# A change to a kernel

A Trainium2 kernel in Tile. Each change is traced through the code before it is run; then its result is given, and at the end why.

## The inputs

From the reference program:

~~~python
kernel_name = 'mk_adj_preln_d1_adj_256_f98fdc'
def setup_inputs(seed: int = 0):
    np.random.seed(seed)
    _w = jnp.asarray
    def _rec_inputs():
        import jax
        import jax.numpy as jnp
        _gk = jax.random.key(seed)
        x = -0.0005207 + 1.001 * jax.random.normal(jax.random.fold_in(_gk, 1), (3327, 256), jnp.float32)
        _a = jax.random.bernoulli(jax.random.fold_in(_gk, 2), 0.00120228, (3327, 3327))
        _a = jnp.logical_or(_a, jnp.eye(3327, dtype=bool))
        _af = _a.astype(jnp.float32)
        _af = _af * jax.random.uniform(jax.random.fold_in(_gk, 3), (3327, 3327), jnp.float32, 0.05, 1)
        adj = _af
        return x, adj
    x, adj = _rec_inputs()
    def _L0_gnn_setup():
        import jax, jax.numpy as jnp
        import numpy as np
        D_IN = 256
        D_ATTN = 64
        STEPS = 2
        TOP_P = 0.9
        TAU = 1.0
        LN_EPS = 1e-05
        N_NODES = 8192
        def _top_p_attention(X, W1, W2, W3):
            q = X @ W1.T @ W2.T
            k = X @ W3.T
            logits = q @ k.T / TAU
            probs = jax.nn.softmax(logits, axis=-1)
            idx = jnp.argsort(-probs, axis=-1)
            sp = jnp.take_along_axis(probs, idx, axis=-1)
            cs = jnp.cumsum(sp, axis=-1)
            keep_sorted = cs - sp < TOP_P
            rows = jnp.arange(probs.shape[0])[:, None]
            mask = jnp.zeros(probs.shape, dtype=bool).at[rows, idx].set(keep_sorted)
            A = probs * mask
            return A / jnp.maximum(A.sum(-1, keepdims=True), 1e-12)
        key = jax.random.key(seed)
        ks = jax.random.split(key, 8)
        N, d, da, steps = (N_NODES, D_IN, D_ATTN, STEPS)
        X = jax.random.normal(ks[0], (N, d), dtype=jnp.float32)
        S = jax.random.uniform(ks[1], (N, N), dtype=jnp.float32)
        W1 = jax.random.normal(ks[2], (da, d), dtype=jnp.float32) / np.sqrt(d)
        W2 = jax.random.normal(ks[3], (da, da), dtype=jnp.float32) / np.sqrt(da)
        W3 = jax.random.normal(ks[4], (da, d), dtype=jnp.float32) / np.sqrt(d)
        U1 = jax.random.normal(ks[5], (steps, d, d), dtype=jnp.float32) / np.sqrt(d)
        U2 = jax.random.normal(ks[6], (steps, d, d), dtype=jnp.float32) / np.sqrt(d)
        ln_g = jnp.ones((d,), dtype=jnp.float32)
        ln_b = jnp.zeros((d,), dtype=jnp.float32)
        return {'X': X, 'S': S, 'W1': W1, 'W2': W2, 'W3': W3, 'U1': U1, 'U2': U2, 'ln_g': ln_g, 'ln_b': ln_b}
    _L0_gnn_all = _L0_gnn_setup()
    _L0_gnn_in = {k: v for k, v in _L0_gnn_all.items() if k in ('W1', 'W2', 'W3', 'U1', 'U2', 'ln_g', 'ln_b', )}
    del _L0_gnn_all
    return {
        "x": x,
        "adj": adj,
        "L0_gnn_W1": _L0_gnn_in["W1"],
        "L0_gnn_W2": _L0_gnn_in["W2"],
        "L0_gnn_W3": _L0_gnn_in["W3"],
        "L0_gnn_U1": _L0_gnn_in["U1"],
        "L0_gnn_U2": _L0_gnn_in["U2"],
        "L0_gnn_ln_g": _L0_gnn_in["ln_g"],
        "L0_gnn_ln_b": _L0_gnn_in["ln_b"],
    }
~~~

## The kernel

This version passes the check below. Parts that the changes do not touch are left out, as marked.

~~~python
import math
from contextlib import ExitStack
import concourse.bass as bass
import concourse.tile as tile
from concourse import mybir
from concourse.masks import make_identity
from concourse._compat import with_exitstack
F32 = mybir.dt.float32
I32 = mybir.dt.int32
I16 = mybir.dt.int16
U8 = mybir.dt.uint8
AF = mybir.ActivationFunctionType
ALU = mybir.AluOpType
AX = mybir.AxisListType
PSUM = bass.MemoryType.PSUM
P = 128
N = 3327
D = 256
DA = 64
NT = (N + P - 1) // P
# ... lines 21 to 42 left out
):
    nc = tc.nc
    const = ctx.enter_context(tc.tile_pool(name="const", bufs=1))
    nodes = ctx.enter_context(tc.tile_pool(name="nodes", bufs=1))
    epool = ctx.enter_context(tc.tile_pool(name="e", bufs=4))
    scan = ctx.enter_context(tc.tile_pool(name="scan", bufs=1))
    adjp = ctx.enter_context(tc.tile_pool(name="adjp", bufs=2))
    tpool = ctx.enter_context(tc.tile_pool(name="tpool", bufs=2))
    row = ctx.enter_context(tc.tile_pool(name="row", bufs=2))
    small = ctx.enter_context(tc.tile_pool(name="small", bufs=4))
    ps_l = ctx.enter_context(tc.tile_pool(name="ps_l", bufs=2, space=PSUM))
    ps_t = ctx.enter_context(tc.tile_pool(name="ps_t", bufs=2, space=PSUM))
    ps_a = ctx.enter_context(tc.tile_pool(name="ps_a", bufs=1, space=PSUM))
    ps_r = ctx.enter_context(tc.tile_pool(name="ps_r", bufs=1, space=PSUM))
    ps_m = ctx.enter_context(tc.tile_pool(name="ps_m", bufs=2, space=PSUM))
# ... lines 58 to 97 left out
    def transposed(rows):
# ... lines 99 to 101 left out
        xT = row.tile([P, ND, P], F32, tag="xT", name="xT", bufs=4)
        nc.scalar.copy(xT, pt[:, :ND, :])
        return xT
    def weights(xa, t, z):
        xT = transposed(xa[:, t, :D])
# ... lines 107 to 109 left out
        q1 = row.tile([DA, P], F32, tag="q1", name="q1")
        nc.scalar.copy(q1, pq[:DA, :P])
        pq2 = ps_m.tile([P, D], F32, tag="pm", name="pq2")
        nc.tensor.matmul(pq2[:DA, :P], w2, q1, start=True, stop=True)
        qT = row.tile([DA, P], F32, tag="qT", name="qT")
        nc.scalar.copy(qT, pq2[:DA, :P])
        e = epool.tile([P, NP], F32, tag="e", name="e")
        for j in range(0, NP, 512):
# ... lines 118 to 120 left out
            nc.scalar.copy(e[:, j : j + w], pl[:, :w])
# ... lines 122 to 173 left out
    def attend(e, xa, dst):
        pa = ps_a.tile([P, D + 1], F32, tag="pa", name="pa")
        for j0 in range(0, NT, 4):
# ... lines 177 to 181 left out
            nc.scalar.copy(eT[:, :w, :], pt[:, :w, :])
            for j in range(w):
                nc.tensor.matmul(pa, eT[:, j, :], xa[:, j0 + j, :],
                                 start=j0 + j == 0, stop=j0 + j == NT - 1)
        ra = small.tile([P, 1], F32, tag="ra", name="ra")
        nc.vector.reciprocal(ra, pa[:, D : D + 1])
        nc.scalar.mul(dst, pa[:, :D], ra)
    def diffuse(xf, t, w, dst):
        pr = ps_r.tile([P, D + 1], F32, tag="pr", name="pr")
        half = NT // 2
        for h in range(2):
            at = adjp.tile([P, half, P], F32, tag="at", name="at")
            nc.sync.dma_start(at, adj[t, :, h * half : (h + 1) * half, :])
            for j in range(half):
                jj = h * half + j
                nc.tensor.matmul(pr[:, :w], at[:, j, :], xf[:, jj, :w],
                                 start=jj == 0, stop=jj == NT - 1)
        if w > D:
            rs = small.tile([P, 1], F32, tag="rs", name="rs")
            nc.vector.tensor_scalar(rs, pr[:, D : D + 1], 1.0, None, ALU.add)
            nc.vector.reciprocal(rrs[:, t : t + 1], rs)
        nc.vector.tensor_tensor(dst, pr[:, :D], xf[:, t, :D], ALU.add)
        nc.gpsimd.tensor_scalar(dst, dst, rrs[:, t : t + 1], None, ALU.mult)
# ... lines 205 to 208 left out
    def finish(t, xf2, xa2):
# ... lines 210 to 215 left out
        pz = ps_m.tile([P, D], F32, tag="pm", name="pz")
        for i, (xT, u, n) in enumerate(parts):
            for c in range(ND):
                nc.tensor.matmul(pz, xT[:, c, :], u[:, n, c, :],
                                 start=i == 0 and c == 0, stop=i == 3 and c == ND - 1)
        y = row.tile([P, D], F32, tag="y", name="y")
        nc.vector.tensor_tensor(y, pz, x0[:, t, :D], ALU.add)
        xr = row.tile([P, D], F32, tag="xr", name="xr")
# ... lines 224 to 232 left out
    for step in range(2):
        xa = (x0, xa1)[step]
        xf = (x0, xf1)[step]
        for t in range(NT):
            xT = transposed(xa[:, t, :D])
# ... lines 238 to 241 left out
            nc.scalar.copy(kT[:, t * P : (t + 1) * P], pk[:DA, :P])
        def start(g):
            z = small.tile([P, 2], F32, tag="z", name="z")
            return z, [weights(xa, t, z[:, i : i + 1]) for i, t in enumerate(groups[g])]
        ready = start(0)
        for g, ts in enumerate(groups):
# ... lines 248 to 251 left out
            for t in ts:
                if step == 0:
                    diffuse(xf, t, D + 1, xf1[:, t, :])
                else:
                    xf2s.append(row.tile([P, D], F32, tag="xf2", name="xf2"))
                    diffuse(xf, t, D, xf2s[-1])
            nucleus(es, z)
            for i, t in enumerate(ts):
                if step == 0:
                    attend(es[i], xa, xa1[:, t, :D])
                else:
                    xa2 = row.tile([P, D], F32, tag="xa2", name="xa2")
                    attend(es[i], xa, xa2)
                    finish(t, xf2s[i], xa2)
import itertools
# ... lines 267 to 273 left out
TOPK = 8 * max(ROUNDS)
# ... lines 275 to 291 left out
def guess_graph_layer(ctx, tc, x, adj, w1t, w2t, w3t, u1t, u2t, ln_g, ln_b, out, flag):
    nc = tc.nc
    const = ctx.enter_context(tc.tile_pool(name="const", bufs=1))
    nodes = ctx.enter_context(tc.tile_pool(name="nodes", bufs=1))
    scan = ctx.enter_context(tc.tile_pool(name="scan", bufs=1))
    adjp = ctx.enter_context(tc.tile_pool(name="adjp", bufs=3))
    tpool = ctx.enter_context(tc.tile_pool(name="tpool", bufs=3))
    row = ctx.enter_context(tc.tile_pool(name="row", bufs=1))
    dram = ctx.enter_context(tc.tile_pool(name="dram", bufs=1, space=bass.MemoryType.DRAM))
    small = ctx.enter_context(tc.tile_pool(name="small", bufs=4))
    ps_l = ctx.enter_context(tc.tile_pool(name="ps_l", bufs=2, space=PSUM))
    ps_t = ctx.enter_context(tc.tile_pool(name="ps_t", bufs=2, space=PSUM))
    ps_a = ctx.enter_context(tc.tile_pool(name="ps_a", bufs=1, space=PSUM))
    ps_r = ctx.enter_context(tc.tile_pool(name="ps_r", bufs=1, space=PSUM))
    V, G, S, PE = nc.vector, nc.gpsimd, nc.scalar, nc.tensor
    rows_of = lambda t: min(P, N - t * P)
    valid = lambda t: 0 <= t < NT
    S.preload_act_table_set("natural_log_exp_and_others")
    x0 = nodes.tile([P, NT, D], F32, tag="x0", name="x0")
    xw = nodes.tile([P, NT, D], F32, tag="xw", name="xw")
    both = nodes.tile([P, 2, HALF, P], F32, tag="both", name="both")
    after = nodes.tile([P, HALF, P], F32, tag="after", name="after")
# ... lines 314 to 357 left out
    gsum = const.tile([DA, DA + 1], F32, tag="gsum", name="gsum")
    G.memset(gsum, 0.0)
# ... lines 360 to 381 left out
    bb = const.tile([P, TOPK + 1], F32, tag="bb", name="bb")
    G.memset(bb[:, 0:1], 0.0)
# ... lines 384 to 395 left out
    def transposed(rows, pt=None, xT=None):
# ... lines 397 to 402 left out
        S.copy(xT, pt[:, :ND, :])
        return xT
    def prep(xT, t):
        j, h = divmod(t, 2)
        pk = ps_t.tile([P, 4, P], F32, tag="pt", name="pk")
        for c in range(ND):
            PE.matmul(pk[:, 0, :], wk[:, c, h * DA : h * DA + P], xT[:, c, :], start=c == 0, stop=c == ND - 1)
        if t in COUNTED:
            for c in range(ND):
                PE.matmul(pk[:, 1, :DA], xT[:, c, :], wk[:, c, :DA], start=c == 0, stop=c == ND - 1)
        kp = (low, high)[h]
        kr = krs[:, t // 2 % 2, :]
        if t in COUNTED:
            S.copy(kr[:, :DA], pk[:, 1, :DA])
        S.copy(after[kp, j, :], pk[kp, 0, :])
        S.copy(query_of(t), pk[query_at(t), 0, :])
        if t not in COUNTED:
            return
        yield
        pg = ps_t.tile([P, 4, P], F32, tag="pt", name="pg")
        PE.matmul(pg[:DA, 0, : DA + 1], kr[:, :DA], kr, start=True, stop=True)
        gt = small.tile([DA, DA + 1], F32, tag="gt", name="gt", bufs=2)
        S.copy(gt, pg[:DA, 0, : DA + 1])
        G.tensor_tensor(gsum, gsum, gt, ALU.add)
    def moments(step, gram):
        gs = small.tile([DA, DA + 1], F32, tag="gs", name="gs", bufs=1)
        n = sum(rows_of(t) for t in COUNTED)
        V.tensor_scalar(gs, gram, 1.0 / n, None, ALU.mult)
        pq = ps_t.tile([P, 4, P], F32, tag="pt", name="pq")
        PE.matmul(pq[:, 0, : DA + 1], w2x[:DA, :], gs, start=True, stop=True)
        V.tensor_copy(qm[:, step, :DA], w2d[:, :DA])
        V.tensor_copy(qm[:, step, DA : DA + 1], pq[:, 0, DA : DA + 1])
        V.tensor_copy(qm[:, step, DA + 1 : 2 * DA + 1], pq[:, 0, :DA])
        V.tensor_scalar(qm[:, step, 2 * DA + 1 :], pq[:, 0, DA : DA + 1], -1.0, None, ALU.mult)
    def project(step, t, queries=True, law=True):
        qp = query_at(t)
        pq = ps_t.tile([P, 4, P], F32, tag="pt", name="pq")
        pm = pq[:, 1:3, :].rearrange("p a b -> p (a b)")[:, : 2 * DA + 2]
        qT = ms = None
        if queries:
            PE.matmul(pq[:, 0, :], w2d[qp, :], query_of(t), start=True, stop=True)
        if law:
            PE.matmul(pm, query_of(t), qm[qp, step, :], start=True, stop=True)
        if queries:
            qT = tpool.tile([P, P], F32, tag="qT", name="qT", bufs=3)
            S.copy(qT, pq[:, 0, :])
        if not law:
            return qT, ms
        mq = small.tile([P, 2 * DA + 2], F32, tag="mq", name="mq", bufs=2)
        S.copy(mq, pm)
        yield
        ms = small.tile([P, 9], F32, tag="ms", name="ms")
        col = lambda k: ms[:, k : k + 1]
        V.scalar_tensor_tensor(mq[:, : DA + 1], mq[:, : DA + 1], 1.0, mq[:, DA + 1 :], ALU.mult, ALU.mult,
                               accum_out=col(1))
        minus = mq[:, 2 * DA + 1 :]
        G.tensor_tensor(col(2), col(1), half[:, 1:2], ALU.pow)
        G.tensor_scalar(ms[:, 3:7], of_s, col(2), 1.0e-4, ALU.mult, ALU.add)
        G.tensor_scalar(col(7), col(1), 0.5, minus, ALU.mult, ALU.subtract)
        G.tensor_scalar(col(7), col(7), 0.25, LNY - 0.25 * math.log(0.1 / N), ALU.mult, ALU.add)
        G.tensor_scalar(col(8), col(1), minus, col(4), ALU.subtract, ALU.add)
        return qT, col
    def laws(ts):
        at = lambda k, a, b: law[:, k, a:b]
        few_of = [ts[h::2][n : n + 3] for n in range(0, len(ts), 3) for h in range(2)]
        for few in filter(len, few_of):
            pq = ps_t.tile([P, 4, P], F32, tag="pt", name="pq")
            pm = pq.rearrange("p a b -> p (a b)")[:, : 3 * (2 * DA + 2)].rearrange("p (t n) -> p t n", t=3)
            for k, t in enumerate(few):
                PE.matmul(pm[:, k, :], query_of(t), qm[query_at(t), 1, :], start=True, stop=True)
            wide = scan.tile([P, NP], F32, tag="w", name="wide")
            mq = wide[:, : 3 * (2 * DA + 2)].rearrange("p (t n) -> p t n", t=3)
            V.tensor_copy(mq[:, : len(few)], pm[:, : len(few)])
            V.tensor_copy(law[:, 2, few[0] : few[-1] + 1 : 2], mq[:, : len(few), DA])
            for k, t in enumerate(few):
                V.scalar_tensor_tensor(mq[:, k, : DA + 1], mq[:, k, : DA + 1], 1.0, mq[:, k, DA + 1 :],
                                       ALU.mult, ALU.mult, accum_out=at(1, t, t + 1))
            yield
        a, b = ts[0], ts[-1] + 1
        s, var, m = (at(k, a, b) for k in range(3))
        S.activation(s, var, AF.Ln, bias=con(7))
        S.activation(s, s, AF.Exp, scale=0.5)
        for k, c in ((3, SQG[0]), (4, SQG[2]), (5, -SQK[0]), (6, -SQK[2])):
            G.tensor_scalar(at(k, a, b), s, c, 1.0e-4, ALU.mult, ALU.add)
        G.tensor_tensor(at(4, a, b), at(4, a, b), var, ALU.add)
        G.tensor_tensor(at(4, a, b), at(4, a, b), m, ALU.add)
        G.tensor_scalar(m, m, 0.25, LNY - 0.25 * math.log(0.1 / N), ALU.mult, ALU.add)
        G.tensor_scalar(var, var, 0.125, None, ALU.mult)
        G.tensor_tensor(var, var, m, ALU.add)
    def law_of(t):
        return lambda k: law[:, {7: 1, 8: 4}.get(k, k), t : t + 1]
    def weights(step, t, live, known=True):
        r = dict(Z=rec[:, step, 3, t : t + 1])
        qT, r["ms"] = yield from project(step, t, law=known and not step)
        if known and step:
            r["ms"] = law_of(t)
        yield
        r["ms"] = r["ms"] or early.get(t)
        r["e"] = e = es[(2, 3, 0, 1, 4, 5)[t % 6] if step else t % 4]
        r["za"] = za = small.tile([P, CUT + 1], F32, tag="za", name="za")
        live[step, t] = r
        w = HALF * P
        wd = w // CUT
        for n in range(CUT):
# ... lines 507 to 513 left out
            if n < CUT - 1:
                S.activation(e.rearrange("p (a n) -> p a n", a=2)[:, :, c : c + wd], pl[:, :, :wd],
                             AF.Exp, accum_out=za[:, n : n + 1])
                yield
# ... lines 518 to 521 left out
    def guessed(r, g):
        r["col"] = col = lambda k: g[:, k : k + 1]
        ms = r["ms"]
        S.activation(r["za"], r["za"], AF.Copy, accum_out=r["Z"])
        S.activation(col(0), r["Z"], AF.Ln)
        S.activation(col(2), col(0), AF.Relu, scale=-0.25, bias=ms(7))
        S.activation(col(2), col(2), AF.Exp, scale=-1.0, bias=con(6))
        S.activation(col(3), col(2), AF.Square, bias=con(3))
        S.activation(col(9), col(3), AF.Exp, scale=ms(3), bias=ms(8))
# ... lines 531 to 535 left out
        S.activation(ja, e, f, bias=guess, scale=sign, accum_out=total)
    def measured_once(r):
        e, ms = r["e"], r["ms"]
        col = guessed(r, small.tile([P, 17], F32, tag="g", name="g"))
        S.activation(col(4), col(2), AF.Square, bias=con(4))
        S.activation(col(11), col(4), AF.Identity, scale=ms(5), bias=ms(6))
        S.activation(col(1), col(0), AF.Exp, scale=-1.0, bias=con(5))
# ... lines 543 to 546 left out
        yield
        oa = small.tile([P, 3], F32, tag="oa", name="oa")
        through(e, AF.Relu, col(9), -1.0, oa[:, 0:1])
        yield
        through(e, AF.Sign, col(9), -1.0, oa[:, 1:2])
        yield
        S.activation(col(3), oa[:, 0:1], AF.Identity, scale=-1.0, bias=col(8))
        S.activation(col(4), oa[:, 1:2], AF.Relu, scale=col(7), bias=col(3))
        S.activation(col(6), col(4), AF.Ln, scale=col(1), bias=con(2))
        S.activation(col(3), col(4), AF.Square, scale=col(1), bias=con(1))
        S.activation(col(3), col(3), AF.Ln, scale=0.5, bias=col(10))
        S.activation(col(3), col(3), AF.Identity, scale=-1.0, bias=col(6))
        S.activation(col(3), col(3), AF.Exp, scale=col(11))
        yield
# ... lines 561 to 565 left out
    def measured_twice(r):
        e, ms = r["e"], r["ms"]
        col = guessed(r, small.tile([P, 18], F32, tag="g", name="g"))
        S.activation(col(1), col(0), AF.Exp, scale=-1.0, bias=con(5))
        S.activation(col(11), col(2), AF.Square, bias=con(4))
        G.tensor_scalar(col(11), col(11), ms(5), ms(6), ALU.mult, ALU.add)
        G.tensor_scalar(col(5), col(1), OFFSET[1], None, ALU.mult)
        yield
        oa = small.tile([P, 3], F32, tag="oa", name="oa")
        through(e, AF.Relu, col(9), -1.0, oa[:, 0:1])
        yield
        through(e, AF.Sign, col(9), -1.0, oa[:, 1:2])
        yield
        V.tensor_scalar(col(3), oa[:, 1:2], float(NP), col(9), ALU.add, ALU.mult)
        V.tensor_scalar(col(4), col(3), 0.5, oa[:, 0:1], ALU.mult, ALU.subtract)
        S.activation(col(6), col(4), AF.Ln, scale=col(1), bias=con(2))
        S.activation(col(6), col(6), AF.Exp, scale=col(11))
        S.activation(col(13), col(6), AF.Copy, scale=col(9))
# ... lines 584 to 586 left out
        yield
        through(e, AF.Sign, col(13), -1.0, oa[:, 2:3])
        yield
# ... lines 590 to 594 left out
        S.activation(col(2), d1, AF.Abs, scale=col(1), bias=con(1))
        S.activation(col(2), col(2), AF.Ln, scale=0.2, bias=col(10))
        S.activation(col(3), d1, AF.Ln, scale=col(1), bias=con(2))
        S.activation(col(2), col(2), AF.Identity, scale=-1.0, bias=col(3))
# ... lines 599 to 602 left out
        yield
        S.activation(col(3), col(2), AF.Exp, scale=col(11))
        yield
# ... lines 606 to 609 left out
    def settle(step, t, r):
        e, col, Z = r["e"], r["col"], r["Z"]
        n = 8 * ROUNDS[step]
        d2 = small.tile([P, 1], F32, tag="d2", name="d2")
        need = small.tile([P, 1], F32, tag="need", name="need")
        w = scan.tile([P, NP], F32, tag="w", name="w")
        V.scalar_tensor_tensor(w, e, col(16), e, ALU.is_lt, ALU.mult, accum_out=d2)
        V.tensor_scalar(need, Z, -0.1, d2, ALU.mult, ALU.add)
        yield
        cand = small.tile([P, NSEG * 8], F32, tag="cand", name="cand", bufs=1)
        for s in range(NSEG):
            V.max(cand[:, 8 * s : 8 * s + 8], w[:, s * SEG : min(NP, (s + 1) * SEG)])
            if s in (NSEG // 2 - 1, NSEG - 1):
                yield
        at = lambda k: rec[:, step, k, t : t + 1]
        V.tensor_reduce(at(0), cand.rearrange("p (s k) -> p s k", k=8)[:, :, 7], AX.X, ALU.max)
        for k in range(ROUNDS[step]):
            b8 = bb[:, 1 + 8 * k : 9 + 8 * k]
            V.max(b8, cand)
            if k < ROUNDS[step] - 1:
                V.match_replace(cand, b8, cand, 0.0)
            if k == 2:
                yield
        b = bb[:, 1 : n + 1]
        cum = small.tile([P, TOPK], F32, tag="cum", name="cum", bufs=1)
        V.tensor_tensor_scan(cum[:, :n], bb[:, :n], bb[:, :n], 0.0, ALU.add, ALU.max)
        dr = small.tile([P, TOPK], F32, tag="dr", name="dr", bufs=1)
        V.tensor_scalar(dr[:, :n], cum[:, :n], need, None, ALU.is_ge)
        V.scalar_tensor_tensor(cum[:, :n], dr[:, :n], BIG, b, ALU.mult, ALU.add)
        V.tensor_reduce(at(1), cum[:, :n], AX.X, ALU.min)
        yield
        r["ra"] = ra = small.tile([P, 1], F32, tag="ra", name="ra")
        if t in (0, NT - 1):
            rb = small.tile([P, 1], F32, tag="rb", name="rb", bufs=1)
            for a, b_, r_ in ((0, FIRST, ra), (FIRST, NP, rb)):
                V.scalar_tensor_tensor(e[:, a:b_], e[:, a:b_], at(1), e[:, a:b_], ALU.is_ge, ALU.mult, accum_out=r_)
            V.tensor_tensor(ra, ra, rb, ALU.add)
        else:
            V.scalar_tensor_tensor(e, e, at(1), e, ALU.is_ge, ALU.mult, accum_out=ra)
        V.reciprocal(ra, ra)
        yield
        V.tensor_tensor(cum[:, :n], dr[:, :n], b, ALU.mult)
        V.tensor_reduce(at(2), cum[:, :n], AX.X, ALU.max)
    def prove(step):
        v8, t, tn, Z = (rec[:, step, k, :] for k in range(4))
        ok = small.tile([P, NT], F32, tag="cum", name="ok", bufs=1)
        o2 = small.tile([P, NT], F32, tag="dr", name="o2", bufs=1)
        V.tensor_tensor(ok, v8, t, ALU.is_lt)
        V.tensor_tensor(o2, tn, t, ALU.is_lt)
        V.tensor_tensor(ok, ok, o2, ALU.mult)
        for a, c, op in ((tn, 0.0, ALU.is_gt), (t, 0.5 * BIG, ALU.is_lt),
                         (Z, 1.0e-30, ALU.is_gt), (Z, BIG, ALU.is_lt)):
            V.scalar_tensor_tensor(ok, a, c, ok, op, ALU.mult)
        V.tensor_scalar(ok, ok, 0.5, None, ALU.is_lt)
        n = N - (NT - 1) * P
        f = small.tile([P, 1], F32, tag="f", name="f")
        V.tensor_reduce(f, ok[:, : NT - 1], AX.X, ALU.add)
        V.tensor_tensor(fl, fl, f, ALU.add)
        V.tensor_tensor(fl[:n], fl[:n], ok[:n, NT - 1 :], ALU.add)
        if step == 0:
            V.tensor_scalar(ok, lists[:, :, LIST - 1], 0.0, None, ALU.is_gt)
            V.tensor_tensor(o2, lists[:, :, LIST], over, ALU.add)
            V.scalar_tensor_tensor(ok, o2, float(P), ok, ALU.is_gt, ALU.add)
            V.tensor_reduce(f, ok, AX.X, ALU.add)
            V.tensor_tensor(fl, fl, f, ALU.add)
    class Sums:
        def __init__(self, step, live, xa, ahead):
            self.step, self.live, self.xa, self.ahead = step, live, xa, ahead
            self.turned, self.eT, self.out = 0, {}, {}
        def turn(self, g, made):
            while self.turned <= min(g + self.ahead, PARTS * (made + 1) - 1):
                t, k = divmod(self.turned, PARTS)
                e, j0 = self.live[self.step, t]["e"], 4 * k
                w = min(4, NT - j0)
                pt = ps_t.tile([P, 4, P], F32, tag="pt", name="pt")
                for j in range(w):
                    PE.transpose(pt[:, j, :], e[:, (j0 + j) * P : (j0 + j + 1) * P], ident)
                eT = tpool.tile([P, 4, P], F32, tag="eT", name="eT", bufs=3)
                S.copy(eT[:, :w, :], pt[:, :w, :])
                self.eT[self.turned] = eT
                self.turned += 1
        def sum(self, g):
# ... lines 692 to 697 stand in the diff
                PE.matmul(self.pa, eT[:, c - 4 * k, :], self.xa[:, j, :], start=c == 0, stop=c == NT - 1)
            if k < PARTS - 1:
# ... lines 700 to 709 stand in the diff
        for t in range(NT):
            fm = small.tile([P, NT], F32, tag="fm", name="fm", bufs=2)
            size = HALF if t < HALVES else AD
            for j0 in range(0, NT, size):
                n = min(size, NT - j0)
                at = (roomy[(2 * t + j0 // HALF) % 4] if t < HALVES else
                      adjp.tile([P, AD, P], F32, tag="at", name="at", bufs=2))
                nc.sync.dma_start(at[:, :n], adj[t, :, j0 : j0 + n, :])
                V.tensor_reduce(fm[:, j0 : j0 + n], at[:, :n], AX.X, ALU.max, apply_absolute_value=True)
                if j0 + n < NT:
                    yield
            V.scalar_tensor_tensor(fm, fm, 0.0, back, ALU.is_gt, ALU.mult)
            V.memset(fm[:, t : t + 1], 0.0)
            ls = lists[:, t, :]
            V.max(ls[:, :8], fm)
            V.match_replace(fm, ls[:, :8], fm, 0.0)
            V.max(ls[:, 8:LIST], fm)
            G.tensor_scalar(index[:, t, :DIRECT], ls[:, :DIRECT], -1.0, float(NONE), ALU.mult, ALU.add)
            of = small.tile([P, LIST], F32, tag="of", name="of", bufs=2)
            V.tensor_scalar(of[:, DIRECT:], ls[:, DIRECT:LIST], 0.0, None, ALU.is_gt, ALU.add,
                            accum_out=over[:, t : t + 1])
            done.append(t)
            yield
    def packed(t):
        assert t in done
        ls, ov = lists[:, t, :], over[:, t : t + 1]
        pb = ps_t.tile([P, 4, P], F32, tag="pt", name="pb")
        PE.matmul(pb[:, 0, :1], upto, ov, start=True, stop=True)
        S.copy(ls[:, LIST:], pb[:, 0, :1])
        yield
        ohs[t] = oh = small.tile([P, P], F32, tag="oh", name="oh", bufs=2)
        V.tensor_scalar(oh, place, ov, ls[:, LIST:], ALU.subtract, ALU.is_lt)
        V.scalar_tensor_tensor(oh, place, ls[:, LIST:], oh, ALU.is_ge, ALU.mult)
    def gathered(t):
        oh = ohs.pop(t)
        ls, n = lists[:, t, :], LIST - DIRECT
        po = ps_t.tile([P, 4, P], F32, tag="pt", name="po")
        PE.matmul(po[:, 0, : n + 1], oh, ls[:, DIRECT:], start=True, stop=True)
        lo = small.tile([P, n], F32, tag="lo", name="lo", bufs=2)
        S.copy(lo, po[:, 0, :n])
        nth = small.tile([P, 1], F32, tag="nth", name="nth")
        S.activation(nth, po[:, 0, n : n + 1], AF.Identity, scale=-1.0, bias=part)
        yield
        of = small.tile([P, LIST], F32, tag="of", name="of", bufs=2)
        V.scalar_tensor_tensor(of[:, :n], place[:, :n], nth, lo, ALU.is_equal, ALU.mult, accum_out=nth)
        G.tensor_scalar(index[:, t, DIRECT:], nth, -1.0, float(NONE), ALU.mult, ALU.add)
        ac = adjp.tile([P, KT, P], F32, tag="ac", name="ac", bufs=2)
        nc.sync.dma_start(ac[:, KT - 1, :], adj[t, :, t, :])
        acs[t] = ac
        G.tensor_tensor(ac[:, KT - 1, :], ac[:, KT - 1, :], ident, ALU.add)
        rows = adj.rearrange("t p j r -> (t p j) r")
        for k in range(KT - 1):
            G.indirect_dma_start(out=ac[:, k, :], out_offset=None, in_=rows,
                                 in_offset=bass.IndirectOffsetOnAxis(ap=index[:, t, k : k + 1], axis=0),
                                 element_offset=t * P * NT * P)
        run(fetched(bx, t, D + 1))
    def fetched(table, t, w):
        xgs[t] = xg = adjp.tile([P, KT - 1, D + 1], F32, tag="xg", name="xg", bufs=2)
        rows = table.rearrange("p j d -> (p j) d")
        for k in range(KT - 1):
            G.indirect_dma_start(out=xg[:, k, :w], out_offset=None, in_=rows,
                                 in_offset=bass.IndirectOffsetOnAxis(ap=index[:, t, k : k + 1], axis=0))
            yield
    def diffuse(ac, xg, own, w):
        pr = ps_r.tile([P, 2 * D], F32, tag="pr", name="pr")
        for k in range(KT):
            PE.matmul(pr[:, :w], ac[:, k, :], own if k == KT - 1 else xg[:, k, :w],
                      start=k == 0, stop=k == KT - 1)
            if k < KT - 1:
                yield
        return pr
# ... lines 781 to 796 stand in the diff
        mv = spread_of(y)
        yield
        xr = row.tile([P, D], F32, tag="xr", name="xr", bufs=1)
        nc.sync.dma_start(xr, x[t * P : (t + 1) * P])
        rstd = inverse(mv)
        nm = small.tile([P, 1], F32, tag="nm", name="nm")
        G.tensor_scalar(nm, mv[:, 0:1], rstd, -1.0, ALU.mult, ALU.mult)
        yield
        if t == NT - 1:
            G.tensor_tensor(xr, xr, bet, ALU.add)
            V.scalar_tensor_tensor(y, y, mv[:, 0:1], gam, ALU.subtract, ALU.mult)
            V.scalar_tensor_tensor(y, y, rstd, xr, ALU.mult, ALU.add)
        else:
            S.activation(y, y, AF.Identity, bias=nm, scale=rstd)
            G.tensor_tensor(y, y, gam, ALU.mult)
            G.tensor_tensor(xr, xr, bet, ALU.add)
            G.tensor_tensor(y, y, xr, ALU.add)
        h = min(P, N - t * P)
        nc.sync.dma_start(out[t * P : t * P + h], y[:h])
    def proof():
        prove(1)
        yield
        pf = ps_t.tile([P, 4, P], F32, tag="pt", name="pf")
        PE.matmul(pf[:1, 0, :1], fl, ones, start=True, stop=True)
        V.tensor_copy(flag, pf[:1, 0, :1])
    live, ohs, acs, xgs, done, early = {}, {}, {}, {}, [], {}
    none = iter(())
    def run(work, n=99):
        for _ in range(n):
            next(work, None)
    def returned(work):
        while True:
            try:
                next(work)
            except StopIteration as end:
                return end.value[1]
    hT = xw.rearrange("p t (c r) -> p t c r", r=P)
    def products():
        for t in range(NT):
            pool, tag = ((ps_r, "pr"), (ps_a, "pa"))[t % 2]
            pz = pool.tile([P, 2 * D], F32, tag=tag, name="pz")
            for c in range(ND):
                PE.matmul(pz, hT[:, t, c, :], u1[:, c].rearrange("p n d -> p (n d)"),
                          start=c == 0, stop=c == ND - 1)
            u = uh[:, t % 4, :]
            (V.tensor_copy if t < MADE and t % 2 or t >= MADE and t % 3 == 0 else S.copy)(u[:, : 2 * D], pz)
            nc.sync.dma_start(ax[t], u[:, :D])
            nc.sync.dma_start(bx[:, t, :], u[:, D:])
            yield
    wide = scan.tile([P, NP], F32, tag="w", name="wide")
    roomy = [e[:, k * HALF * P : (k + 1) * HALF * P].rearrange("p (j r) -> p j r", r=P)
             for e in (wide, es[2]) for k in range(2)]
    lister, product = listed(), products()
    begun = [weights(0, t, live, False) for t in range(3)]
    pgram = ps_a.tile([P, 2 * D], F32, tag="pa", name="pgram")
    scaled, turned, made = {}, {}, {}
    for q in range(HALF + 5):
        if 0 <= q - 3 < HALF:
            k, pk = q - 3, made.pop(q - 3)
            V.tensor_copy(both[:, :, k, :], pk[:, :2, :])
            if 2 * k in COUNTED:
                V.tensor_copy(krs[:, k % 2, :DA], pk[:, 2, :DA])
        if q < HALF:
            mv = small.tile([P, 2, 2], F32, tag="mv2", name="mv2", bufs=2)
            rn = small.tile([P, 2, 2], F32, tag="rn2", name="rn2", bufs=3)
            for h in range(2):
                st = small.tile([P, 6], F32, tag="bn", name="st")
                V.bn_stats(st, x0[:, 2 * q + h, :])
                V.bn_aggr(mv[:, h, :], st)
            G.tensor_scalar(rn[:, 0, :], mv[:, :, 1], LN_EPS, None, ALU.add)
            G.tensor_tensor(rn[:, 0, :], rn[:, 0, :], half[:, 0::3], ALU.pow)
            G.tensor_tensor(rn[:, 1, :], mv[:, :, 0], rn[:, 0, :], ALU.mult)
            G.tensor_scalar(rn[:, 1, :], rn[:, 1, :], -1.0, None, ALU.mult)
            scaled[q] = rn
        if q >= 5:
            run(lister, 1)
        if 0 <= q - 2 < HALF:
            k, pt = q - 2, turned.pop(q - 2)
            S.copy(hT[:, 2 * k : 2 * k + 2].rearrange("p t c r -> p (t c) r"), pt)
            pk = ps_t.tile([P, 4, P], F32, tag="pt", name="pk")
            for h in range(2):
                for c in range(ND):
                    PE.matmul(pk[:, h, :], wk[:, c, h * DA : h * DA + P], hT[:, 2 * k + h, c, :],
                              start=c == 0, stop=c == ND - 1)
            if 2 * k in COUNTED:
                for c in range(ND):
                    PE.matmul(pk[:, 2, :DA], hT[:, 2 * k, c, :], wk[:, c, :DA], start=c == 0, stop=c == ND - 1)
            made[k] = pk
        if 0 <= q - 1 < HALF:
            k, rn = q - 1, scaled.pop(q - 1)
            pt = ps_t.tile([P, 4, P], F32, tag="pt", name="pt")
            for h in range(2):
                t = 2 * k + h
                S.activation(x0[:, t, :], x0[:, t, :], AF.Relu, bias=rn[:, 1, h : h + 1], scale=rn[:, 0, h : h + 1])
                for c in range(ND):
                    PE.transpose(pt[:, 2 * h + c, :], x0[:, t, c * P : (c + 1) * P], ident)
            turned[k] = pt
        if 0 <= q - 4 < HALF and 2 * (q - 4) in COUNTED:
            k = q - 4
            kr = krs[:, k % 2, :]
            PE.matmul(pgram[:DA, : DA + 1], kr[:, :DA], kr, start=2 * k == COUNTED[0], stop=2 * k == COUNTED[-1])
        if q == 6:
            run(begun[0], 1)
        if q in (8, 11, 14):
            run(begun[0], 1)
        if q in (9, 12):
            run(begun[q // 3 - 2], 1)
        if q == 5:
            for n in range(2):
                nc.sync.dma_start(u1[:, :, n], u1t[n].rearrange("(c p) e -> p c e", p=P))
        if q == 10:
            pw = ps_t.tile([P, 4, P], F32, tag="pt", name="pw")
            PE.transpose(pw[:, 0, :], w2d, ident)
            S.copy(w2x, pw[:, 0, :])
    moments(0, pgram[:DA, : DA + 1])
    for k in range(3):
        early[k] = returned(project(0, k, queries=False))
    live[0, 0]["ms"] = early[0]
    run(begun[0])
    run(packed(0))
    for n in range(2):
# ... lines 918 to 923 stand in the diff
        nc.sync.dma_start(*((own[:, :D], vx[:, t, :]) if step else (own, bx[:, t, :])))
        s1 = row.tile([P, D], F32, tag="s1", name="s1", bufs=4)
        nc.sync.dma_start(s1, (sx if step else ax)[t])
        a, w = acs.pop(t), D + 1 - step
        pr = yield from diffuse(a, xgs.pop(t), own[:, :w], w)
        if step == 0:
            nc.sync.dma_start(cx[t], a.rearrange("p k r -> p (k r)"))
        yield
        if step == 0:
            V.reciprocal(rr, pr[:, D : D + 1])
        V.scalar_tensor_tensor(s1, pr[:, :D], rr, s1, ALU.mult, ALU.add)
        if step == 0:
            nc.sync.dma_start(vx[:, t, :], s1)
        else:
            live["f", t] = s1
    def refetch(t):
        acs[t] = adjp.tile([P, KT, P], F32, tag="ac", name="ac", bufs=2)
        nc.sync.dma_start(acs[t].rearrange("p k r -> p (k r)"), cx[t])
        yield from fetched(vx, t, D)
    PLAN = (("mdsssa", "mcdsssa", "edawwp", "msda", "mpdea", "gdwwq", "emgq"),
# ... lines 944 to 950 stand in the diff
    fetching = itertools.chain(*(refetch(t) for t in range(NT)))
    LATE = (1, 4)
    BLOCKS = ({}, {1: (0, 1), 2: ()})
    trace, begin = nc.cur_bb.bb.instructions, len(nc.cur_bb.bb.instructions)
    work = dict(m=none, d=none, f=none)
    later = {}
    ordered = []
    for step in range(2):
        sums = Sums(step, live, xw if step else x0, AHEAD[step])
        for i in range(-1, NT + 2):
            if step == 0 and i == NT - 3:
                begun = [weights(1, t, live, False) for t in range(3)]
            if step == 1 and i == -1:
                ordered.append(len(trace))
            if step == 1 and i == -1:
                run(begun[0])
                prove(0)
                for e in es[4:]:
                    G.memset(e[:, N:NP], 0.0)
            work.update(
                n=work["m"],
# ... lines 972 to 995 stand in the diff
                work["b"] = itertools.islice(product, MADE if i else NT)
            for k in range(PARTS):
                g = PARTS * (i - 1) + k - LATE[step]
# ... lines 999 to 1005 stand in the diff
                for n in BLOCKS[step].get(k, (0,)) if summing else ():
                    ended = sums.sum(g + n)
                    if ended and step == 0:
                        live["r", ended[0]] = ended[1]
                    elif ended:
                        work["f"] = finish(ended[0], live.pop(("f", ended[0])), *ended[1])
            if step == 1 and i == -1:
                run(work["m"])
            if step == 0 and i == -1:
                G.memset(es[2][:, N:NP], 0.0)
            if step and i < 1:
# ... lines 1017 to 1026 stand in the diff
        for one_, next_ in zip(queue, queue[1:]):
            tc.add_manual_dep(next_, one_.name, IN_ORDER, reason="order of the text")
@with_exitstack
def tile_graph_layer(ctx, tc, *args):
    keep = ctx.enter_context(tc.tile_pool(name="keep", bufs=1))
    flag = keep.tile([1, 1], I32, tag="flag", name="flag")
    guess_graph_layer(tc, *args, flag)
    failed = tc.nc.values_load(flag[0:1, 0:1], min_val=0, max_val=1 << 20)
    with tc.If(failed > 0):
        search_graph_layer(tc, *args)
def kernel(x, adj, L0_gnn_W1, L0_gnn_W2, L0_gnn_W3, L0_gnn_U1, L0_gnn_U2, L0_gnn_ln_g, L0_gnn_ln_b):
    import numpy as np
    import concourse.bacc as bacc
    from concourse.bass_utils import run_bass_kernel_spmd
    xp = np.zeros((NP, D), np.float32)
    xp[:N] = np.asarray(x)
    ap = np.zeros((NP, NP), np.float32)
    ap[:N, :N] = np.asarray(adj)
    given = {
        "x": xp,
        "adj": ap.reshape(NT, P, NT, P).transpose(0, 3, 2, 1),
        "w1t": np.asarray(L0_gnn_W1).T,
        "w2t": np.asarray(L0_gnn_W2).T,
        "w3t": np.asarray(L0_gnn_W3).T,
        "u1t": np.asarray(L0_gnn_U1).transpose(0, 2, 1),
        "u2t": np.asarray(L0_gnn_U2).transpose(0, 2, 1),
        "ln_g": np.asarray(L0_gnn_ln_g).reshape(1, D),
        "ln_b": np.asarray(L0_gnn_ln_b).reshape(1, D),
    }
    nc = bacc.Bacc("TRN2", target_bir_lowering=False, num_devices=1)
    arrays, args = {}, []
    for name, a in given.items():
        a = np.ascontiguousarray(a)
        arrays[f"in_{name}"] = a
        args.append(nc.dram_tensor(f"in_{name}", a.shape, mybir.dt.from_np(a.dtype), kind="ExternalInput").ap())
    args.append(nc.dram_tensor("out_0", (N, D), F32, kind="ExternalOutput").ap())
    with tile.TileContext(nc) as tc:
        tile_graph_layer(tc, *args)
    r = run_bass_kernel_spmd(nc, [arrays], core_ids=[0])
    return r.results[0]["out_0"]
~~~

## The check

Each version is built for the chip and then run in the instruction-level simulator with its race detector on. The run must end, and the outputs must be finite and agree with the reference within bounds. A version can fail by a data race, a semaphore race, a deadlock, NaN or inf, wrong values, a read of memory that it has not written, or a refusal by the build. The simulator fills memory that was never written with NaN and refuses most reads of bytes that still belong to an earlier tile. Tile gives a tile its slot at its first write; tiles of one tag take their slots in the order in which the code first writes them, while other ready work may be reordered; a deadlock over slots is found when the kernel is built.

## Change 1, to the kernel above

~~~diff
--- before.py
+++ after.py
@@ -692,6 +692,10 @@
             t, k = divmod(g, PARTS)
             if k == 0:
                 self.pa = ps_a.tile([P, 2 * D], F32, tag="pa", name="pa")[:, :D]
+                if not self.step:
+                    self.dst = row.tile([P, D], F32, tag="xa", name="xa", bufs=2)
+                    if rows_of(t) < P:
+                        V.memset(self.dst, 0.0)
             eT = self.eT.pop(g)
             for c in range(4 * k, min(4 * k + 4, NT)):
                 j = c % HALF * 2 + c // HALF
@@ -700,10 +704,7 @@
                 return None
             if self.step:
                 return t, (self.pa, self.live.pop((self.step, t))["ra"])
-            n = rows_of(t)
-            dst = row.tile([P, D], F32, tag="xa", name="xa", bufs=2)
-            if n < P:
-                V.memset(dst, 0.0)
+            n, dst = rows_of(t), self.dst
             S.activation(dst[:n], self.pa[:n], AF.Copy, scale=self.live.pop((self.step, t))["ra"][:n])
             return t, dst
     def listed():
@@ -781,16 +782,21 @@
     def first_end(t):
         aT = transposed(live.pop(("r", t)))
         yield
+        if t == NT - 1:
+            yield from prep(aT, t)
+            yield
         pz = ps_r.tile([P, 2 * D], F32, tag="pr", name="pz")
         for c in range(ND):
             PE.matmul(pz, aT[:, c, :], u2[:, c].rearrange("p n d -> p (n d)"), start=c == 0, stop=c == ND - 1)
-        S.copy(xw[:, t, :], pz[:, D:])
+        copy = V.tensor_copy if t == NT - 1 else S.copy
+        copy(xw[:, t, :], pz[:, D:])
         sv = row.tile([P, D], F32, tag="sv", name="sv", bufs=2)
-        S.copy(sv, pz[:, :D])
+        copy(sv, pz[:, :D])
         G.tensor_tensor(sv, sv, x0[:, t, :], ALU.add)
         nc.sync.dma_start(sx[t], sv)
-        yield
-        yield from prep(aT, t)
+        if t < NT - 1:
+            yield
+            yield from prep(aT, t)
     def finish(t, y, pa, ra):
         V.scalar_tensor_tensor(y, pa, ra, y, ALU.mult, ALU.add)
         yield
@@ -918,6 +924,13 @@
         nc.sync.dma_start(u2[:, :, n], u2t[n].rearrange("(c p) e -> p c e", p=P))
     nc.sync.dma_start(gam, ln_g.to_broadcast([P, D]))
     nc.sync.dma_start(bet, ln_b.to_broadcast([P, D]))
+    def foreseen():
+        moments(1, gsum)
+        for t in range(3):
+            yield
+            early[t] = returned(project(1, t, queries=False))
+            if (1, t) in live:
+                live[1, t]["ms"] = early[t]
     def spread(step, t):
         rr = rrs[:, t : t + 1]
         own = row.tile([P, D + 1], F32, tag="own", name="own", bufs=2)
@@ -944,7 +957,10 @@
             ("llcmss", "lnms", "lwwnfd", "lcmdsssggggg", "fsmwqdf", "llmdf", "lmwd"))
     LAST = {NT - 1: ("cfss", "cn", "nd", "sss", "fdddddsf", "f", ""), NT: ("c", "", "", "ff", "ff", "fv", "f"),
             NT + 1: ("fv", "f", "", "", "f", "f", "f")}
-    OPEN = {-1: ("llcmss", "lnms", "lwwnfd", "lcmdsssggggg", "fmgswqdf", "llmdf", "lmwfdm"),
+    END = {NT - 1: ("mdsss", "mcdsss", "edwwp", "msd", "mpde", "gdwwq", "emgql"),
+           NT: ("l", "cl", "el", "", "e", "", "e"),
+           NT + 1: ("", "ee", "ssw", "ess", "sssss", "ssss", "")}
+    OPEN = {-1: ("llcmss", "lnms", "lnfd", "lcmdsssggggg", "fmgsqdf", "llmwdf", "lmwfdm"),
             0: ("cmssggg", "nms", "wwnfd", "cmdsss", "fsmgwqdf", "mdf", "mwd"),
             1: ("cmss", "nms", "wwnfd", "cmdsssggggg", "fsmwqdf", "mgdf", "mwd")}
     OPEN[2] = OPEN[3] = OPEN[1]
@@ -972,24 +988,30 @@
                 c=work["d"],
                 d=settle(step, i, live[step, i]) if valid(i) else none,
                 m=measured(step, live[step, i + 1]) if valid(i + 1) else none,
-                s=spread(step, i - 2 + 2 * step) if valid(i - 2 + 2 * step) else none,
+                s=(itertools.chain(spread(0, NT - 2), spread(0, NT - 1)) if step == 0 and i == NT + 1 else
+                   spread(step, i - 2 + 2 * step) if valid(i - 2 + 2 * step) and (step or i < NT) else none),
                 w=later.pop((step, i + 2), none),
                 e=first_end(i - 2) if step == 0 and valid(i - 2) else none,
                 a=itertools.islice(lister, 9 if i else 3) if step == 0 else none,
                 p=packed(i + 1) if step == 0 and i >= 0 and valid(i + 1) else none,
                 g=fetching if step else gathered(i) if valid(i) else none,
                 b=none, q=none, v=proof() if step and i == NT else work.get("v", none),
-                l=laws(range(3, NT)) if step and i == -1 else work["l"] if step and i == 0 else none,
+                l=laws(range(3, NT)) if step and i == -1 else work["l"] if step and i == 0 else
+                  foreseen() if step == 0 and i == NT - 1 else work.get("l", none) if not step else none,
             )
             if i >= 0 and valid(i + 3):
                 later[step, i + 3] = weights(step, i + 3, live)
                 work["q"] = itertools.islice(later[step, i + 3], 2 - step)
-            if step == 0 and i >= NT - 2 and i < NT + 1:
+            if step == 0 and i == NT + 1:
+                work["w"] = begun[0]
+            if step == 1 and i == 0:
+                work["w"] = begun[2]
+            if step == 0 and i >= NT - 2 and i < NT:
                 work["w"] = itertools.islice(begun[i - NT + 2], CUT - 1)
             if step == 0 and i >= NT - 3 and i < NT:
                 work["q"] = itertools.islice(begun[i - NT + 3], 1)
             if i == -1:
-                work["w"] = begun[1] if step == 0 else itertools.chain(begun[1], begun[2])
+                work["w"] = begun[1]
             if step == 0 and i == 0:
                 work["w"] = begun[2]
             if step == 0 and i < 1:
@@ -999,7 +1021,7 @@
                 summing = valid(g // PARTS)
                 if step and valid((g + AHEAD[1]) // PARTS):
                     sums.turn(g + (k == 2), min(i, NT - 1))
-                for c in "bb" + ({**OPEN, **LAST}.get(i, PLAN[1]) if step else PLAN[0])[k]:
+                for c in "bb" + ({**OPEN, **LAST}.get(i, PLAN[1]) if step else END.get(i, PLAN[0]))[k]:
                     next(work[c], None)
                 if summing and not step:
                     sums.turn(g, min(i, NT - 1))
@@ -1017,10 +1039,6 @@
                 next(fetching)
             for c in ("lcnwqsepb" if i > -1 else "cnwqsepb") if step else "cmwqsepgb":
                 run(work[c])
-            if step == 0 and i == NT:
-                moments(1, gsum)
-                for t in range(3):
-                    live[1, t]["ms"] = returned(project(1, t, queries=False))
     run(work["f"])
     for engine, since in ((PE.engine, begin), (S.engine, begin), (V.engine, begin), (G.engine, ordered[0])):
         queue = [i for i in trace[since:] if i.engine == engine]
~~~

### Trace

1. The hunks, in order.
   - `Sums.sum`: in step 0 the `xa` tile (`row`, bufs=2) is created at `k == 0`. The last tile's `V.memset` moves there, and the closing activation uses `self.dst`.
   - `first_end`: for `t == NT - 1`, `prep` and one extra `yield` come before `pz` (`ps_r`, tag `pr`), and the two copies go to VectorE. Other tiles keep the old order.
   - `foreseen()`: new generator holding `moments(1, gsum)` and three `project(1, t, queries=False)` calls. It touches `qm`, tags `pt`, `gs`, `mq`, `ms`, and `early`.
   - `END` and `OPEN[-1]`: new letter schedules for step 0 at i = 25, 26, 27 and step 1 at i = -1.
   - `work.update`: at step 0, `s` is empty at i = 26 and is a chain of `spread(0, 24)` and `spread(0, 25)` at i = 27. `l` carries `foreseen`, and `w` for `begun[0..2]` is redistributed.
   - Letter loop: step 0 now reads `END.get(i, PLAN[0])`.
   - Tail: the old moments/project block at i == NT is removed.

2. Constants. N = 3327 gives NT = 26. The keys are cut as HALF = 13 tile pairs. The plans have seven entries, consistent with PARTS = 7 (26 tiles in fours). Step 0 ends at i = NT + 1 = 27. With LATE[0] = 1, g = 7(i-1) + k - 1.

3. `xa` tile. Does the early memset take a slot still in use? Tile 25's `k == 0` is g = 175, at i = 26, k = 1. Tile 24's last part is g = 174, at i = 26, k = 0, so its activation is written first. The slot of tile 23 is needed. Its reader, the transposes of `first_end(23)`, is at i = 25, k = 2 (`"edwwp"`). Both reads and writes are in text order, so this closes. Rows 127 and up of tile 25 are zeroed before `dst[:n]` is written, as `transposed` needs.

4. `foreseen`. Where does it run? `l` is created at i = 25. `"emgql"` runs `moments(1, gsum)` at i = 25, k = 6. Projects 0, 1, 2 follow at i = 26, k = 0, 1, 2 (`"l"`, `"cl"`, `"el"`). Is `gsum` complete? `COUNTED` is in a part left out. If it held 24, that tile's share would be missing, because `prep(…, 24)` is the third `e` of i = 26, at k = 6. That would weaken a guess, which `prove` checks and which `tc.If(failed > 0)` backs up, so it does not by itself give wrong output.

5. `ms` slots and stale names. `small` has four buffers. `run(work[c])` over `"cmwqsepgb"` finishes `measured` of tile 25 at i = 24, so the new `ms` tiles follow the last step-0 readers. `(1, 0)` enters `live` during `w` at i = 24 and `(1, 1)` at i = 25, and `live[1, t]["ms"] = early[t]` replaces their stale step-0 value. `begun[2]` has made only its `q` step. It resumes at step 1, i = 0, where `early.get(t)` already holds the new value. `measured(1, live[1, 2])` is formed at i = 1, after `run(work["w"])`. This closes.

6. Last key chunk of `begun[0]`. It now runs at i = 27, k = 2 (`"ssw"`). Are all keys in `after`? `prep(…, 24)` is done by i = 26, k = 6. `prep(…, 25)` is in the second `e` of i = 27, k = 1 (`"ee"`), ahead of the `w`. `live["r", 25]` comes from g = 181, at i = 27, k = 0. The order holds.

7. VectorE copies of `pz`. VectorE may read PSUM, and `xw` and `sv` are fp32 in SBUF, so the operands are legal. The GpSimd add reads only `sv` and `x0`.

8. The `pr` bank at i = 25 and 26. `ps_r` has `bufs=1`, and both `diffuse` and `first_end` take tag `pr` from it. `diffuse` emits one matmul per resume and yields between them, so any `pz` must fall outside an open `diffuse`. The step-1 plan gives five `g` per tile, and `fetched` yields KT - 1 times, which suggests KT = 6 and seven resumes per `spread`. `PLAN[0]` agrees: 3 + 3 + 1 = 7 `s` before the second `e`, which makes `pz`. At i = 25, END gives `"mdsss"`, `"mcdsss"`, `"msd"`, again seven `s` before the `e` of `"mpde"`. At i = 26 `s` is empty, so `pz` of tile 24 at k = 4 finds the bank free.

9. The same count at i = 27. The entry is `("", "ee", "ssw", "ess", "sssss", "ssss", "")`.
   - k = 1: the first `e` runs `transposed` and stops at its `yield`. The second runs `prep(aT, 25)` and stops at the new `yield`. The early pass counts only `2 * k in COUNTED` and closes its group with `2 * k == COUNTED[-1]`, so the counted tiles are even. Tile 25 therefore leaves `prep` by `return` without a yield.
   - k = 2: the first `s` enters `spread(0, 24)`. There is no yield before `yield from diffuse(...)`, so it creates `pr` and emits matmul k = 0. The second `s` emits matmul k = 1.
   - k = 3: the `e` comes before its two `s`. This third resume creates `pz = ps_r.tile(..., tag="pr")` and emits its matmuls.

10. Is `pr` of tile 24 free there? After two resumes only k = 0 and 1 are emitted. Matmul k = 2 follows in the next `s`. Even without the inferred KT = 6, the `DIRECT` columns plus `index[:, t, DIRECT:]` give at least two gathered columns, so KT is at least 3 and a matmul remains. The reads `V.reciprocal(rr, pr[:, D : D + 1])` and `V.scalar_tensor_tensor(s1, pr[:, :D], ...)` come later still. The only slot is released after all of these.

11. Could the scheduler run the remaining `pr` matmuls first? The tail says `for engine, since in ((PE.engine, begin), ...` with `tc.add_manual_dep(next_, one_.name, IN_ORDER, ...)`, which ties every TensorE instruction from `begin` on to its predecessor in the text. So `pr` matmul k = 2 must follow `pz`'s matmuls. `pz`'s first matmul must wait for the release of `pr`, and that release needs `pr` matmul k = 2. This is a closed cycle. The Trainium skill's PSUM page gives 8 banks per partition, but spare banks would not help here, since the pool grants this tag a single slot.

12. Remaining places. Two spreads need 14 resumes at KT = 6. The entry has 13 `s`, and `run(work["s"])` supplies the rest, but this comes after the cycle. `OPEN[-1]` moves `w` and `q` letters later, and the closing `run` of `w` still completes `begun[1]`, so nothing is lost there.

13. Weighing. The accesses in steps 3 to 7 close, or fall back on the proof flag. The one fault that does not depend on a schedule is `pz` inside the open `diffuse` at i = 27, k = 3: one slot, with TensorE held in text order. The forecast is a slot deadlock that the build finds.

Verdict before the run: it deadlocks (chance of passing: 8 in 100).

### Result

The version deadlocked.

~~~text
DeadlockException: Deadlock detected!
Tile xr_9466 (needed by I-9467, InstDMACopy from kernel.py::806) is waiting for a slot of tag 'xr' (without tag= or offset=, a tile's tag is its name) of pool 'row' (bufs=1); all of that tag's slots are held by xr_9230.
Tile ac_8623 (needed by I-8624, InstDMACopy from kernel.py::954) is waiting for a slot of tag 'ac' (without tag= or offset=, a tile's tag is its name) of pool 'adjp' (bufs=2); all of that tag's slots are held by ac_8080, ac_8304.
Tile own_8719 (needed by I-8720, InstDMACopy from kernel.py::937) is waiting for a slot of tag 'own' (without tag= or offset=, a tile's tag is its name) of pool 'row' (bufs=2); all of that tag's slots are held by own_8493, own_8521.
Tile s1_9072 (needed by I-9073, InstDMACopy from kernel.py::939) is waiting for a slot of tag 's1' (without tag= or offset=, a tile's tag is its name) of pool 'row' (bufs=4); all of that tag's slots are held by s1_8495, s1_8523, s1_8721, s1_8872.
Tile pz_8505 (needed by I-8506, InstMatmult from kernel.py::790) is waiting for a slot of tag 'pr' of pool 'ps_r' (bufs=1); all of that tag's slots are held by pr_8497.
If the tiles on a line above must be live at the same time, raise bufs= for their tag or give some of them another tag.
  line 1081, in kernel: with tile.TileContext(nc) as tc:
~~~

## Trying a fix

Steps 9 to 11 found this fault: pz_8505, needed by I-8506 at line 790, is the third "e" at i = 27, and pr_8497, which holds the only 'pr' slot, is the product opened by the two "s" before it. The xr, ac, own and s1 lines follow from it.

~~~diff
--- before.py
+++ after.py
@@ -960,5 +960,5 @@
     END = {NT - 1: ("mdsss", "mcdsss", "edwwp", "msd", "mpde", "gdwwq", "emgql"),
            NT: ("l", "cl", "el", "", "e", "", "e"),
-           NT + 1: ("", "ee", "ssw", "ess", "sssss", "ssss", "")}
+           NT + 1: ("", "ee", "essw", "ss", "sssss", "ssss", "")}
     OPEN = {-1: ("llcmss", "lnms", "lnfd", "lcmdsssggggg", "fmgsqdf", "llmwdf", "lmwfdm"),
             0: ("cmssggg", "nms", "wwnfd", "cmdsss", "fsmgwqdf", "mdf", "mwd"),
~~~

The third "e" now writes and evacuates pz before spread(0, 24) creates pr, so every TensorE instruction behind pz no longer holds its slot. prep of tile 25 still comes first, and the last "w" still follows it. The 13 "s" stay, and at i = 25 and 26 no pz falls into an open product. What weighs against it is a second fault behind the deadlock, such as a slot or a value in the rescheduled opening of step 1. Chance of passing: 82 in 100.

The patched version passed the check.

The pass confirms steps 9 to 11, and the check found no second fault behind the deadlock; the patched version was not run on a chip. The patch cures the fault: `pz` comes before the first `s`, and all 13 `s` stay. It gives up the part of the change that placed `pz` between TensorE matmuls of `spread(0, 24)`. By the code, `"eee"` at k = 1 would give the same order.

## Why change 1 failed

A tile of a single-slot tag can be written only after the earlier tile's last use. That use must therefore not stand behind the new tile's first write in an enforced order. Here `ps_r` has `bufs=1`, and the manual dependencies over `PE.engine` enforce the order of the text. Before the change, `PLAN[0]` protected these lines: seven `s` finished a tile's `spread` before the `e` that made `pz`.

On a chip. The build stops while the instructions are being ordered, so no program exists and nothing reaches a chip.

The trace in hindsight. The forecast was right, and steps 8 to 11 decided it. Step 9's claim that `prep` of tile 25 returns without a yield is an inference, since `COUNTED` is left out; the order of the tiles in the message agrees with it. KT = 6 in steps 8 and 12 is likewise inferred from the letters, though step 10 does not need it. `PLAN[0]` recounts to seven `s` before the second `e`, and the i = 27 entry to 13 `s`. The doubt in step 4 about `gsum` rests on `COUNTED` too; the patched version keeps the schedule of `foreseen` and passed. Step 12 is false in two asides that do not bear on the cycle. `itertools.chain` passes from the end of the first spread into the second within one resume, so at KT = 6 the two spreads need 13 resumes, not 14, and the 13 `s` supply them all. `OPEN[-1]` keeps its `q` at k = 4, which is not moved, and its `w` letters drop from four to two, at k = 5 and k = 6.

To carry over. When a schedule change interleaves generators that take tiles of one single-slot tag, and manual dependencies fix engines to text order, replay the letters and check that no use of the earlier tile stands, in the enforced orders, behind the first write of the next tile of that tag.
